# A change to a kernel

A Trainium2 kernel in raw Bass. Each change is traced through the code before it is run; then its result is given, and at the end why.

## The inputs

The reference program's inputs, by name, type and shape:

~~~text
x: float32 [4, 96, 64, 64]
L0_conv_ln_g: float32 [2, 96]
L0_conv_ln_b: float32 [2, 96]
L0_conv_in_w: float32 [2, 96, 384]
L0_conv_conv_w: float32 [2, 192, 4]
L0_conv_conv_b: float32 [2, 192]
L0_conv_xproj_w: float32 [2, 192, 38]
L0_conv_dt_w: float32 [2, 6, 192]
L0_conv_dt_b: float32 [2, 192]
L0_conv_A_log: float32 [2, 192, 16]
L0_conv_Dp: float32 [2, 192]
L0_conv_out_w: float32 [2, 192, 96]
L0_conv_gp_w: float32 [96, 96]
L0_conv_gp_b: float32 [96]
L0_conv_fus_w: float32 [96, 192]
L0_conv_fus_b: float32 [96]
L0_conv_bn_g: float32 [96]
L0_conv_bn_b: float32 [96]
L1_conv_in_w_a: float32 [192, 96]
L1_conv_conv_w_a: float32 [96, 1, 3, 3]
L1_conv_conv_b_a: float32 [96]
L1_conv_xproj_w_a: float32 [4, 22, 96]
L1_conv_dt_w_a: float32 [4, 96, 6]
L1_conv_dt_b_a: float32 [4, 96]
L1_conv_A_logs_a: float32 [384, 8]
L1_conv_Ds_a: float32 [384]
L1_conv_ln_g_a: float32 [96]
L1_conv_ln_b_a: float32 [96]
L1_conv_out_w_a: float32 [96, 96]
L1_conv_in_w_b: float32 [192, 96]
L1_conv_conv_w_b: float32 [96, 1, 3, 3]
L1_conv_conv_b_b: float32 [96]
L1_conv_xproj_w_b: float32 [4, 22, 96]
L1_conv_dt_w_b: float32 [4, 96, 6]
L1_conv_dt_b_b: float32 [4, 96]
L1_conv_A_logs_b: float32 [384, 8]
L1_conv_Ds_b: float32 [384]
L1_conv_ln_g_b: float32 [96]
L1_conv_ln_b_b: float32 [96]
L1_conv_out_w_b: float32 [96, 96]
L2_attn_w1: float32 [192, 96]
L2_attn_bn1_gamma: float32 [192]
L2_attn_bn1_beta: float32 [192]
L2_attn_bn1_mean: float32 [192]
L2_attn_bn1_var: float32 [192]
L2_attn_r: float32 [192, 192]
L2_attn_i: float32 [192, 192]
L2_attn_rb: float32 [192]
L2_attn_ib: float32 [192]
L2_attn_w2: float32 [96, 192]
L2_attn_bn2_gamma: float32 [96]
L2_attn_bn2_beta: float32 [96]
L2_attn_bn2_mean: float32 [96]
L2_attn_bn2_var: float32 [96]
L2_ffn_W1: float32 [384, 96]
L2_ffn_b1: float32 [384]
L2_ffn_W2: float32 [96, 384]
L2_ffn_b2: float32 [96]
L3_attn_Wqkv: float32 [96, 288]
L3_attn_bqkv: float32 [288]
L3_attn_Wff: float32 [96, 96]
L3_attn_bff: float32 [96]
L3_ffn_W1: float32 [384, 96]
L3_ffn_b1: float32 [384]
L3_ffn_W2: float32 [96, 384]
L3_ffn_b2: float32 [96]
~~~

## The kernel

This version passes the check below. Parts that the changes do not touch are left out, as marked.

~~~python
from contextlib import ExitStack
import numpy as np
import concourse.bass as bass
from concourse import mybir
F32 = mybir.dt.float32
BF16 = mybir.dt.bfloat16
F16 = mybir.dt.float16
F8 = mybir.dt.float8e5
ALU = mybir.AluOpType
ACT = mybir.ActivationFunctionType
C = 96
B = 4
HW = 64
L = HW * HW
T = 512
UNITS = B * L // T
EXP_LN = "natural_log_exp_and_others"
def wait(eng, semaphore, value):
    if isinstance(value, int) and value <= 0:
        return
    eng.wait_ge(semaphore, value)
class Phase:
    def __init__(self, nc, ctx, name):
        self.nc, self.ctx, self.name = nc, ctx, name
    def sb(self, name, shape, dt=F32):
        return self.ctx.enter_context(self.nc.sbuf_tensor(f"{self.name}_{name}", shape, dt))
    def ps(self, name, shape=(128, T), dt=F32):
# ... lines 28 to 34 stand in the diff
    HB = C // 32
    BLOCKS = 2 * HB
    G = BLOCKS * QUADS
    HG = G // 2
    RING_P = 16
    LAG = 2
    RING_H = 6
    RING_A = 4
    R = 6
    K = 4
    with nc.cleanup_on_exit(), ExitStack() as ctx:
# ... lines 46 to 58 left out
        w_out = p.sb("w_out", [C, 2, C])
        a_log = p.sb("a_log", [128, G])
        a_exp = p.sb("a_exp", [128, G])
        a_neg = p.sb("a_neg", [128, G])
        sel = p.sb("sel", [C, HB, 128])
        gather = p.sb("gather", [128, 32])
        mean_w = p.sb("mean_w", [C, C])
        eps = p.sb("eps", [C, 1])
        xin = p.sb("xin", [C, 2, T])
# ... lines 68 to 74 stand in the diff
        tails = p.sb("tails", [C, UNITS + B, K - 1])
        raw = p.sb("raw", [C, 4, T])
        xz = p.sb("xz", [C, 2, 4, T])
        xc, sz = xz[:, :, 0:2], xz[:, :, 2:4]
        sp_abs = p.sb("sp_abs", [C, 2, T])
# ... lines 80 to 86 stand in the diff
        prod = p.sb("prod", [128, RING_P, T])
# ... lines 88 to 96 stand in the diff
        pre = [p.ps(f"pre{k}") for k in range(2)]
        s_w = p.sem("w")
        s_set = p.sem("set")
        s_wconv = p.sem("wconv")
# ... lines 101 to 105 left out
        s_ln, s_rstd, s_xh, s_h, s_tail = p.sem("ln"), p.sem("rstd"), p.sem("xh"), p.sem("h"), p.sem("tail")
        s_xz, s_raw, s_silu = p.sem("xz"), p.sem("raw"), p.sem("silu")
        s_dd, s_sp = p.sem("dd"), p.sem("sp")
        s_spa, s_spe = p.sem("spa"), p.sem("spe")
# ... lines 110 to 116 stand in the diff
                                             p.sem("store"))
        NW = 14
        def dbx_bank(g):
            b, i = divmod(g, QUADS)
            return (u_rep if i == QUADS - 1 else dbx)[(b if i == QUADS - 1 else b + i) % 2]
        def bodies(eng, body):
            body(0, 0, True, True)
            body(1, 1, True, True)
            with eng.Fori(1, UNITS // 2 - 2) as i:
                body(2 * i, 0, True, True)
                body(2 * i + 1, 1, True, True)
            for n in range(UNITS - 4, UNITS):
                body(n, n % 2, n + 1 < UNITS, n + 2 < UNITS)
        block = ctx.enter_context(nc.Block())
        @block.sync
        def _(sp):
# ... lines 133 to 136 left out
            for dst, src in ((conv_b, "conv_b"), (dt_b, "dt_b"), (skip, "skip"), (ln_g, "ln_g"), (ln_b, "ln_b"),
                             (x_dt, "x_dt"), (w_dt, "w_dt"), (w_out, "w_out"), (a_log, "a_log"),
                             (sel, "sel"), (gather, "gather"),
                             (w_bc, "bc")):
                sp.dma_start(dst[:], w[src]).then_inc(s_w, 16)
            sp.dma_start(xin[:, 0], x_in[:, 0]).then_inc(s_xin[0], 16)
            sp.dma_start(xin[:, 1], x_in[:, 1]).then_inc(s_xin[1], 16)
            def spread_bc(v, done, landed):
                sp.wait_ge(s_bc, done)
                sp.dma_start(bc_rows[v], bc[:]).then_inc(s_bc_out, 16)
                sp.wait_ge(s_bc_out, landed)
                by_state = bc_rows[v].rearrange("(a n) t -> n a t", n=NB)
# ... lines 149 to 156 stand in the diff
                    wait(sp, s_mean, read)
                    sp.dma_start(xin[:, 1 - u], x_in[:, bass.ds(load, 1)].rearrange("c a t -> c (a t)")
                                 ).then_inc(s_xin[1 - u], 16)
                wait(sp, s_xo, last)
                sp.dma_start(xres[:, u], x_in[:, bass.ds(now, 1)].rearrange("c a t -> c (a t)")
                             ).then_inc(s_xres[u], 16)
                if not (isinstance(n, int) and n == 0):
                    wait(sp, s_xo, now)
                    sp.dma_start(x_out[:, bass.ds(last, 1)].rearrange("c a t -> c (a t)"), xo[:]
# ... lines 166 to 175 stand in the diff
            sp.wait_ge(s_store, 16 * UNITS)
        @block.tensor
        def _(pe):
            pe.wait_ge(s_w, 16 * NW)
            for half in range(2):
                if half:
                    pe.wait_ge(s_wd, 1)
                nc.tensor.matmul(y[:, 0:2 * C], x_dt[:, half * C:half * C + C], w_dt[:],
# ... lines 184 to 187 left out
            def mean(m, v):
                pe.wait_ge(s_xin[v], 16 * (m // 2 + 1) if isinstance(m, int) else 8 * (m - v) + 16)
                wait(pe, s_raw, 4 * m)
                nc.tensor.matmul(pre[0][0:C], mean_w[:], xin[:, v], start=True, stop=True).then_inc(s_mean, 1)
            def var(m, v):
                pe.wait_ge(s_sq, m + 1)
                pe.wait_ge(s_xm, m + 1)
                nc.tensor.matmul(pre[0][0:C], mean_w[:], sq[:], start=True, stop=True).then_inc(s_var, 1)
            def convolve(m, j, k):
                if k == 0:
                    pe.wait_ge(s_h, m + 1)
                    pe.wait_ge(s_tail, m + 1)
                    wait(pe, (s_relu, s_bc)[j], (2 * m - 1, m)[j])
                mm = nc.tensor.matmul(pre[1 - j][0:C], w_conv[:, k, j * C:j * C + C], h[:, k:k + T],
                                      start=(k == 0), stop=(k == K - 1))
                if k == K - 1:
                    mm.then_inc(s_xz, 1)
            def project_z(m, j):
                pe.wait_ge(s_raw, 4 * m + j + 1)
                nc.tensor.matmul(pre[1 - j][0:C], w_in[:, (2 + j) * C:(3 + j) * C], h[:, K - 1:K - 1 + T],
# ... lines 208 to 216 stand in the diff
                    last = nc.tensor.matmul(pre[1 - half][0:wide], w_proj[:, kh, at:at + wide],
# ... lines 218 to 239 stand in the diff
                g = HG * half + QUADS * (HB - 1) + i
                pe.wait_ge(s_prod, G * n + g + 1)
                for c in range(HB):
                    last = nc.tensor.matmul(y[32 * c:32 * c + 32], gather[:],
                                            prod[:, (G * u + HG * half + QUADS * c + i) % RING_P],
# ... lines 245 to 256 stand in the diff
                elif s >= 22:
                    project_z(m, s - 22)
# ... lines 259 to 269 stand in the diff
                        pe.wait_ge(s_scan, G * n + s + 1)
                        rep_input(u if b + 2 < BLOCKS else 1 - u, (b + 2) % BLOCKS)
                    if has_ahead:
# ... lines 273 to 280 stand in the diff
                    elif at + G - HG < QUADS and not (isinstance(n, int) and n == 0):
                        sum_quad(n - 1, 1 - u, 1, at + G - HG)
            for s in range(G):
                ahead_step(s, 0, 0)
            for s in range(G):
# ... lines 286 to 292 stand in the diff
            for i in range(QUADS - LAG, QUADS):
                sum_quad(UNITS - 1, 1, 1, i)
            project_out(UNITS - 1, 0)
            project_out(UNITS - 1, 1)
        @block.scalar
        def _(act):
            act.wait_ge(s_w, 16 * NW)
            nc.scalar.preload_act_table_set(EXP_LN)
            nc.scalar.activation(a_exp[:], a_log[:], ACT.Exp).then_inc(s_aexp, 1)
            act.wait_ge(s_aexp, 1)
            nc.scalar.mul(a_neg[:], a_exp[:], -1.0).then_inc(s_a, 1)
            for half in range(2):
                act.wait_ge(s_wd_ps, half + 1)
                nc.scalar.activation(w_proj[:, half, 0:2 * C], y[:, 0:2 * C], ACT.Copy).then_inc(s_wd, 1)
            act.wait_ge(s_set, 3)
# ... lines 308 to 317 stand in the diff
                wait(act, s_tail, m)
                nc.scalar.activation(h[:, K - 1:K - 1 + T], xh[:], ACT.Identity, bias=ln_b[:], scale=ln_g[:]
                                     ).then_inc(s_h, 1)
            def to_raw(m, j):
                act.wait_ge(s_xz, 4 * m + j + 1)
                wait(act, s_silu, m)
                if j < 2:
                    nc.scalar.activation(raw[:, j], pre[1 - j][0:C], ACT.Identity, bias=conv_b[:, j:j + 1]
                                         ).then_inc(s_raw, 1)
                else:
                    nc.scalar.activation(raw[:, j], pre[3 - j][0:C], ACT.Copy).then_inc(s_raw, 1)
            def silus(m, v):
                act.wait_ge(s_raw, 4 * m + 4)
                wait(act, s_ysk, 2 * (m - 1))
                wait(act, s_yg, 2 * (m - 1))
                nc.scalar.activation(xz[:, v], raw[:], ACT.Silu).then_inc(s_silu, 1)
                nc.scalar.preload_act_table_set(EXP_LN)
            def softplus_begin(m, half):
                act.wait_ge(s_dd, 2 * m + half + 1)
                wait(act, s_du, 3 * m)
                nc.scalar.activation(sp_abs[:, half], pre[1 - half][0:C], ACT.Abs, bias=dt_b[:, half:half + 1]
                                     ).then_inc(s_spa, 1)
                nc.scalar.activation(sp_relu[:, half], pre[1 - half][0:C], ACT.Relu, bias=dt_b[:, half:half + 1]
                                     ).then_inc(s_relu, 1)
            def softplus_end(m, half):
                act.wait_ge(s_spa, 2 * m + half + 1)
                nc.scalar.activation(sp_exp[:, half], sp_abs[:, half], ACT.Exp, scale=-1.0).then_inc(s_spe, 1)
                act.wait_ge(s_spe, 2 * m + half + 1)
                nc.scalar.activation(sp_ln[:, half], sp_exp[:, half], ACT.Ln, bias=1.0).then_inc(s_sp, 1)
            def copy_bc(m):
# ... lines 348 to 350 left out
                nc.scalar.activation(bc[:], pre[0][C:C + 2 * N], ACT.Copy).then_inc(s_bc, 1)
            def square(m):
                act.wait_ge(s_xm, m + 1)
                wait(act, s_var, m)
                nc.scalar.activation(sq[:], xm[:], ACT.Square).then_inc(s_sq, 1)
# ... lines 356 to 383 stand in the diff
                        nc.scalar.activation(carry[:, bass.ds(at, 1)], hs[:, (s - RING_A) % RING_H, T - 1:T], ACT.Copy
                                             ).then_inc(s_carry, 1)
                    if has_ahead:
                        ahead_step(s, n + 2)
                    if has_next:
# ... lines 389 to 397 left out
        def _(dve):
            nc.vector.memset(mean_w[:], 1.0 / C).then_inc(s_set, 1)
            nc.vector.memset(eps[:], 1e-5).then_inc(s_set, 1)
# ... lines 401 to 405 left out
            for k in range(K):
                last = nc.vector.tensor_tensor(w_conv[:, k], w_in[:, 0:2 * C], taps[:, k], ALU.mult)
            last.then_inc(s_wconv, 1)
            def centre(m, v):
                dve.wait_ge(s_mean, m + 1)
                wait(dve, s_xh, m)
                wait(dve, s_sq, m)
                nc.vector.tensor_tensor(xm[:], xin[:, v], pre[0][0:C], ALU.subtract).then_inc(s_xm, 1)
            def times_b(n, v, g):
                if g == 0:
                    dve.wait_ge(s_bc_rep, 64 * n + 64)
                b, i = divmod(g, QUADS)
                dve.wait_ge(s_rep_u, BLOCKS * n + b + 1)
                if i < QUADS - 1:
                    wait(dve, s_scan, G * n + g - (2, 2, 1)[i])
# ... lines 421 to 434 stand in the diff
                    if s + 1 < G:
                        times_b(n, u, s + 1)
                    elif has_next:
                        times_b(n + 1, 1 - u, 0)
                    dve.wait_ge(s_dA, G * n + s + 1)
                    dve.wait_ge(s_dbx, G * n + s + 1)
                    wait(dve, s_prod, G * n + s - RING_H + 1)
                    wait(dve, s_carry, G * n + s - RING_H + 1)
                    at = G * n + s
# ... lines 444 to 456 stand in the diff
            times_b(0, 0, 0)
            bodies(dve, body)
            add_skip(UNITS - 1, 1, 1)
            residual(UNITS - 1, 1)
        @block.gpsimd
        def _(pool):
# ... lines 463 to 469 left out
            def normalise(m):
                pool.wait_ge(s_rstd, m + 1)
                wait(pool, s_h, m)
# ... lines 473 to 487 stand in the diff
                    before = (s - RING_P) % G
                    wait(pool, s_red, 2 * QUADS * (n + (s - RING_P) // G) + QUADS * (before // HG) + before % QUADS + 1)
                    if s == 0:
# ... lines 491 to 513 stand in the diff
            for s in range(G):
                ahead_step(s, 1)
                next_step(s, 0, 0)
            bodies(pool, body)
            gate(UNITS - 1, 1, 1)
def fusion_phase(nc, name, x_orig, mamba, x_res, x_norm, w):
    CH = L // T
    P2 = HW + 2
    with nc.cleanup_on_exit(), ExitStack() as ctx:
# ... lines 523 to 531 left out
        eps = p.sb("eps", [C, 1])
        total = p.sb("total", [C, B])
        gp = p.sb("gp", [C, B])
        bias = p.sb("bias", [C, B])
# ... lines 536 to 538 left out
        scale = p.sb("scale", [C, 1])
# ... lines 540 to 551 left out
        acc = [p.ps(f"acc{k}") for k in range(4)]
        small = p.ps("small")
        small2 = p.ps("small2")
        s_w, s_x0, s_m, s_eps = p.sem("w"), [p.sem(f"x0{b}") for b in range(B)], [p.sem(f"m{b}") for b in range(B)], p.sem("eps")
        s_total, s_gp_ps, s_gp, s_b_ps, s_bias = (p.sem("total"), p.sem("gp_ps"), p.sem("gp"), p.sem("b_ps"),
                                                  p.sem("bias"))
        s_mm, s_ob, s_st, s_bn, s_ln, s_rs, s_scale, s_shift = (
            p.sem("mm"), p.sem("ob"), p.sem("st"), p.sem("bn"), p.sem("ln"), p.sem("rs"), p.sem("scale"),
# ... lines 560 to 563 left out
        s_norm, s_frame, s_out, s_zero = p.sem("norm"), p.sem("frame"), p.sem("out"), p.sem("zero")
        block = ctx.enter_context(nc.Block())
        @block.sync
        def _(sp):
# ... lines 568 to 574 left out
            for b in range(B):
                sp.wait_ge(s_res, b + 1)
                sp.dma_start(x_res[:, b], ob[:, b]).then_inc(s_out, 16)
# ... lines 578 to 580 left out
            sp.wait_ge(s_out, 16 * B)
# ... lines 582 to 600 left out
        def _(act):
# ... lines 602 to 604 left out
            nc.scalar.activation(gp[:], small[0:C, 0:B], ACT.Relu, bias=cols[:, 0:1], scale=1.0 / L).then_inc(s_gp, 1)
            act.wait_ge(s_b_ps, 1)
            nc.scalar.activation(bias[:], small[0:C, 0:B], ACT.Identity, bias=cols[:, 1:2]).then_inc(s_bias, 1)
# ... lines 608 to 615 left out
            nc.scalar.activation(ln[:], bn[:, 1:2], ACT.Ln, bias=eps[:]).then_inc(s_ln, 1)
            act.wait_ge(s_ln, 1)
            nc.scalar.activation(rs[:], ln[:], ACT.Exp, scale=-0.5).then_inc(s_rs, 1)
            act.wait_ge(s_shift, 1)
            for b in range(B):
                nc.scalar.activation(ob[:, b], ob[:, b], ACT.Identity, bias=shift[:], scale=scale[:]).then_inc(s_aff, 1)
            act.wait_ge(s_chain, 4)
            nc.scalar.activation(gln[:], gvar[:], ACT.Ln, bias=eps[:]).then_inc(s_gln, 1)
            act.wait_ge(s_gln, 1)
            nc.scalar.activation(grs[:], gln[:], ACT.Exp, scale=-0.5).then_inc(s_grs, 1)
            act.wait_ge(s_gsh, 1)
            act.wait_ge(s_zero, 1)
            for b in range(B):
                wait(act, s_frame, 16 * b)
                nc.scalar.activation(framed[:, 1:HW + 1, 1:HW + 1], ob[:, b].rearrange("c (y x) -> c y x", x=HW),
                                     ACT.Identity, bias=gsh[:, b:b + 1], scale=grs[:, b:b + 1]).then_inc(s_norm, 1)
# ... lines 632 to 635 left out
        def _(dve):
            nc.vector.memset(eps[:], 1e-5).then_inc(s_eps, 1)
# ... lines 638 to 648 left out
            nc.vector.tensor_tensor(scale[:], rs[:], cols[:, 2:3], ALU.mult).then_inc(s_scale, 1)
            dve.wait_ge(s_scale, 1)
            dve.wait_ge(s_bn, 1)
            nc.vector.tensor_tensor(tmp[:], bn[:, 0:1], scale[:], ALU.mult).then_inc(s_scale, 1)
            dve.wait_ge(s_scale, 2)
            nc.vector.tensor_tensor(shift[:], cols[:, 3:4], tmp[:], ALU.subtract).then_inc(s_shift, 1)
            for b in range(B):
                dve.wait_ge(s_aff, b + 1)
                nc.vector.tensor_tensor(ob[:, b], ob[:, b], x0[:, b], ALU.add).then_inc(s_res, 1)
# ... lines 658 to 663 left out
            nc.vector.tensor_tensor(gm2[:], gmv[:, :, 0], gmv[:, :, 0], ALU.mult).then_inc(s_chain, 1)
            dve.wait_ge(s_chain, 1)
            nc.vector.tensor_tensor(gsq[:], gm2[:], gmv[:, :, 1], ALU.add).then_inc(s_chain, 1)
# ... lines 667 to 669 left out
            nc.vector.tensor_tensor(gm2[:], gneg[:], gneg[:], ALU.mult).then_inc(s_scale, 1)
# ... lines 671 to 673 left out
            nc.vector.scalar_tensor_tensor(gsh[:], gneg[:], -1.0, grs[:], op0=ALU.mult, op1=ALU.mult).then_inc(s_gsh, 1)
def ss2d_phase(nc, name, x_in, x_out, bc_rows, w, residual=None):
    N = 8
    D = 4
    NB = 4
    BLOCKS = C // 32
    G = 2 * BLOCKS
    GC = D * G
# ... lines 682 to 684 left out
    ROWS = T // HW
    P2 = HW + 2
    RING_H = 6
    RING_P = 8
    LAG = 3
    RING_A = 4
    with nc.cleanup_on_exit(), ExitStack() as ctx:
# ... lines 692 to 702 left out
        w_out = p.sb("w_out", [C, C])
        a_log = p.sb("a_log", [128, GC])
        a_exp = p.sb("a_exp", [128, GC])
        a_neg = p.sb("a_neg", [128, GC])
        sel = p.sb("sel", [C, BLOCKS, 128])
        gather = p.sb("gather", [128, 32])
        mean_w = p.sb("mean_w", [C, C])
        eps = p.sb("eps", [C, 1])
        slab = p.sb("slab", [C, ROWS + 2, P2])
        zin = p.sb("zin", [C, ROWS, P2])
        xres = p.sb("xres", [C, T])
        xc = p.sb("xc", [C, 2 * L])
# ... lines 715 to 717 left out
        sp_ln = p.sb("sp_ln", [C, T])
        sp_relu = p.sb("sp_relu", [C, T])
        du = p.sb("du", [C, D, 2, T])
# ... lines 721 to 724 left out
        dA = p.sb("dA", [128, 4, T])
# ... lines 726 to 729 left out
        lnv = p.sb("lnv", [C, T])
        rstd = p.sb("rstd", [C, T])
        xh = p.sb("xh", [C, T])
        yn = p.sb("yn", [C, T])
        sz = p.sb("sz", [C, T])
        yg = p.sb("yg", [C, T])
        xo = p.sb("xo", [C, ROWS, P2])
        delta_rep = p.ps("delta_rep")
        u_rep = [p.ps(f"u_rep{k}") for k in range(2)]
        dbx_even = p.ps("dbx_even")
        y = [p.ps(f"y{k}", (C, T)) for k in range(2)]
        pre = [p.ps(f"pre{k}") for k in range(2)]
# ... lines 742 to 744 left out
        s_dd, s_spa, s_spe, s_sp, s_delta, s_du = (p.sem("dd"), p.sem("spa"), p.sem("spe"), p.sem("sp"),
                                                   p.sem("delta"), p.sem("du"))
        s_bc, s_bc_out, s_bc_rep = p.sem("bc"), p.sem("bc_out"), p.sem("bc_rep")
        s_relu, s_zr = p.sem("relu"), p.sem("zr")
        s_rep_d, s_rep_u, s_dA, s_dbx, s_scan, s_prod, s_carry, s_red = (
            p.sem("rep_d"), p.sem("rep_u"), p.sem("dA"), p.sem("dbx"), p.sem("scan"), p.sem("prod"),
            p.sem("carry"), p.sem("red"))
        s_acc = p.sem("acc")
        s_mean, s_xm, s_sq, s_var, s_ln, s_rstd, s_xh, s_yn = (
            p.sem("mean"), p.sem("xm"), p.sem("sq"), p.sem("var"), p.sem("ln"), p.sem("rstd"), p.sem("xh"),
            p.sem("yn"))
        s_zin, s_z, s_sz, s_yg, s_xres, s_out, s_xo, s_store = (
# ... lines 757 to 778 left out
        PRE = 3
# ... lines 780 to 800 left out
        def _(sp):
# ... lines 802 to 840 left out
            with sp.Fori(1, CH // 2) as i:
                for v in range(2):
                    at, done = values(sp, (2 * i + v) * ROWS * P2, 2 * i + v - 1)
# ... lines 844 to 848 left out
            def body(n, has_conv, has_out, has_next):
                if has_conv:
                    at, done = values(sp, (n + CH) // CH * P2 * P2 + (n + CH) % CH * ROWS * P2, n + CH)
                    sp.wait_ge(s_conv, done)
                    load_slab(at)
                if has_out:
                    f = n - CH
                    at, at_res, at_z, done, edge = values(
# ... lines 857 to 862 left out
                for k in range(D):
                    if has_next or k + PRE < D:
                        count, landed = values(sp, D * n + k + PRE + 1, 16 * (D * n + k + PRE + 1))
# ... lines 866 to 878 left out
            last = (B - 1) * P2 * P2 + P2
# ... lines 880 to 900 left out
        def _(pe):
# ... lines 902 to 908 left out
            def convolve(first, end, v=0, bank=pre[1]):
                for t in range(first, end):
                    dy, dx = divmod(t, 3)
                    last = nc.tensor.matmul(split(bank[0:C]), taps[:, t], slabs[v][:, dy:dy + ROWS, dx:dx + HW],
# ... lines 913 to 915 left out
            def project(m, k, image, r, all_rows):
                if k:
                    pe.wait_ge(s_xc, all_rows)
                nc.tensor.matmul(split(pre[0][0:C + 2 * N]), w_proj[:, k], by_direction(xc, image, r, k),
                                 start=True, stop=True).then_inc(s_dd, 1)
# ... lines 921 to 931 left out
            def project_out(f):
                pe.wait_ge(s_yg, f + 1)
                nc.tensor.matmul(pre[1][0:C], w_out[:], yg[:], start=True, stop=True).then_inc(s_out, 1)
            def rep_delta(k, c):
                nc.tensor.matmul(delta_rep[:], sel[:, c], du[:, k, 0], start=True, stop=True).then_inc(s_rep_d, 1)
# ... lines 937 to 939 left out
            def sum_half(j, k, i):
# ... lines 941 to 943 left out
                for c in range(BLOCKS):
                    last = nc.tensor.matmul(y[k % 2][32 * c:32 * c + 32], gather[:], prod[:, (G * k + 2 * c + i) % RING_P],
# ... lines 946 to 1073 left out
            def softplus_begin(j, k):
                act.wait_ge(s_dd, j + 1)
                wait(act, s_delta, j)
                nc.scalar.activation(sp_abs[:], pre[0][0:C], ACT.Abs, bias=dt_b[:, k:k + 1]).then_inc(s_spa, 1)
                nc.scalar.activation(sp_relu[:], pre[0][0:C], ACT.Relu, bias=dt_b[:, k:k + 1]).then_inc(s_relu, 1)
            def softplus_end(j):
                act.wait_ge(s_spa, j + 1)
                nc.scalar.activation(sp_exp[:], sp_abs[:], ACT.Exp, scale=-1.0).then_inc(s_spe, 1)
                act.wait_ge(s_spe, j + 1)
                nc.scalar.activation(sp_ln[:], sp_exp[:], ACT.Ln, bias=1.0).then_inc(s_sp, 1)
# ... lines 1084 to 1368 left out
        self.eps = p.sb("eps", [C, 1])
        self.xm = p.sb("xm", [C, RING, T])
        self.sq = p.sb("sq", [C, 2, T])
        self.lnv = p.sb("lnv", [C, 2, T])
        self.rstd = p.sb("rstd", [C, 2, T])
# ... lines 1374 to 1378 left out
        self.s_ln, self.s_rstd, self.s_xh = p.sem("ln"), p.sem("rstd"), p.sem("xh")
# ... lines 1380 to 1431 left out
def ffn_phase(nc, name, x_in, x_out, w):
    HID = 4 * C
    J = HID // 128
    HB = 4
# ... lines 1436 to 1442 left out
    with nc.cleanup_on_exit(), ExitStack() as ctx:
# ... lines 1444 to 1456 left out
        eps = p.sb("eps", [C, 1])
        xm = p.sb("xm", [C, RING_X, T])
        sq = p.sb("sq", [C, 3, T])
        lnv = p.sb("lnv", [C, 2, T])
        rstd = p.sb("rstd", [C, 2, T])
# ... lines 1462 to 1472 left out
        s_mean, s_xm, s_sq, s_var, s_ln, s_rstd, s_x8 = (
            p.sem("mean"), p.sem("xmset"), p.sem("sqset"), p.sem("var"), p.sem("ln"), p.sem("rstdset"), p.sem("x8set"))
        s_hid, s_sum, s_act = p.sem("hid"), p.sem("sum"), p.sem("act")
        s_h8, s_out, s_o16, s_y16, s_res, s_store = (
            p.sem("h8set"), p.sem("out"), p.sem("o16"), p.sem("y16set"), p.sem("res"), p.sem("store"))
# ... lines 1478 to 1576 left out
        def _(pool):
# ... lines 1578 to 1586 left out
            def add(n):
# ... lines 1588 to 1722 left out
        self.first = [p.ps(f"first{k}") for k in range(2)]
        self.second = [p.ps(f"second{k}") for k in range(2)]
        self.s_first, self.s_mid = p.sem("first"), p.sem("mid")
# ... lines 1726 to 1772 left out
def fourier_in_phase(nc, name, x_in, scratch, w):
    with nc.cleanup_on_exit(), ExitStack() as ctx:
# ... lines 1775 to 1781 left out
        eps = p.sb("eps1", [C + 1, 1])
        lnv = p.sb("lnw", [C + 1, HID2])
        rs = p.sb("rs", [C + 1, HID2])
        scale = p.sb("scale", [C + 1, HID2])
# ... lines 1786 to 1792 left out
        s_ln, s_rs, s_scale, s_w1a, s_real, s_bare = (p.sem("lnw"), p.sem("rsw"), p.sem("scalew"), p.sem("w1a"),
# ... lines 1794 to 1809 left out
        def _(pe):
# ... lines 1811 to 1815 left out
            def products(c, j, bank):
                b, n2 = c // NC8, c % NC8 * NC8 + 2 * j
                for k in range(2):
                    tokens = xn[:, b * L + n2 + k:(b + 1) * L:HW]
                    last = nc.tensor.matmul(bank[0:HW, k * HID2:(k + 1) * HID2], tokens, w1a[:],
# ... lines 1821 to 1856 left out
def fourier_mid_phase(nc, name, spectrum, scratch, w):
    RING = 3
    with nc.cleanup_on_exit(), ExitStack() as ctx:
# ... lines 1860 to 1868 left out
        def _(sp):
            def load(c):
# ... lines 1871 to 1887 left out
        def _(pe):
# ... lines 1889 to 1892 left out
            def products(c, j, bank):
                for k in range(2):
                    i = 2 * j + k
                    last = nc.tensor.matmul(bank[:, k * HID2:(k + 1) * HID2], mk[:, c % NC8 * NC8 + i],
# ... lines 1897 to 1903 left out
        def _(dve):
            def middle(pair, place, bank):
                nc.vector.tensor_scalar(place, bank, 0.0, None, op0=ALU.max).then_inc(dft.s_mid, 1)
            dft.vector(dve, middle)
def fourier_out_phase(nc, name, x_in, x_out, spectrum, w):
    RING = 3
    with nc.cleanup_on_exit(), ExitStack() as ctx:
# ... lines 1911 to 1916 left out
        eps = p.sb("eps", [C, 1])
        lnv = p.sb("lnv", [C, 1])
        rs = p.sb("rs", [C, 1])
        scale = p.sb("scale", [C, 1])
# ... lines 1921 to 1926 left out
        s_w, s_x, s_eps, s_ln, s_rs, s_scale, s_drop, s_shift = (
# ... lines 1928 to 1931 left out
        s_o_ps, s_o, s_res, s_out = p.sem("ops"), p.sem("oset"), p.sem("res"), p.sem("out")
        block = ctx.enter_context(nc.Block())
        @block.sync
        def _(sp):
            def load(c):
# ... lines 1937 to 1946 left out
            for b in range(B):
                sp.dma_start(x[:, b], x_in(b)).then_inc(s_x, 16)
            for c in range(RING, CHUNKS):
                load(c)
            for b in range(B):
                sp.wait_ge(s_res, NC8 * (b + 1))
                sp.dma_start(x_out(b), x[:, b]).then_inc(s_out, 16)
            sp.wait_ge(s_out, 16 * B)
        @block.tensor
        def _(pe):
            def inverse(c):
# ... lines 1958 to 1960 left out
                for i in range(NC8):
                    for h in range(2):
                        last = nc.tensor.matmul(y_ps[c % 2][h][0:C, i * HW:(i + 1) * HW],
                                                src[:, c % RING, i, h * C:(h + 1) * C],
                                                gn[:, c % NC8 * NC8 + i], start=True, stop=True)
                last.then_inc(s_y_ps, 1)
            def project(c):
                wait(pe, s_o, c - 1)
                for h in range(2):
                    pe.wait_ge(s_y[h], c + 1)
                    last = nc.tensor.matmul(o_ps[c % 2][0:C], w2[:, h], y[:, c % 2, h], start=(h == 0), stop=(h == 1))
                last.then_inc(s_o_ps, 1)
# ... lines 1973 to 1979 left out
        def _(act):
# ... lines 1981 to 1983 left out
            nc.scalar.activation(lnv[:], cols[:, 3:4], ACT.Ln, bias=eps[:]).then_inc(s_ln, 1)
            act.wait_ge(s_ln, 1)
            nc.scalar.activation(rs[:], lnv[:], ACT.Exp, scale=-0.5).then_inc(s_rs, 1)
# ... lines 1987 to 1992 left out
            for c in range(CHUNKS):
# ... lines 1994 to 1997 left out
                nc.scalar.activation(o[:, c % 2], o_ps[c % 2][0:C], ACT.Identity, bias=shift[:], scale=scale[:]
                                     ).then_inc(s_o, 1)
        @block.vector
        def _(dve):
            nc.vector.memset(eps[:], 1e-5).then_inc(s_eps, 1)
            dve.wait_ge(s_rs, 1)
            dve.wait_ge(s_w, 48)
            nc.vector.tensor_tensor(scale[:], rs[:], cols[:, 0:1], ALU.mult).then_inc(s_scale, 1)
            dve.wait_ge(s_scale, 1)
            nc.vector.tensor_tensor(drop[:], cols[:, 2:3], scale[:], ALU.mult).then_inc(s_drop, 1)
# ... lines 2008 to 2015 left out
            for c in range(CHUNKS):
# ... lines 2017 to 2021 left out
                nc.vector.tensor_tensor(xs, xs, o[:, c % 2].rearrange("c (n m) -> c n m", m=HW), ALU.add
                                        ).then_inc(s_res, 1)
def conv_attn_hybrid(nc, x_units, x_images, out, w):
    def scratch(name, *shape):
        return nc.dram_tensor(name, shape, F32, kind="Internal").ap()
    seq = [scratch(f"seq{i}", C, UNITS, T) for i in range(2)]
    hybrid = scratch("hybrid", C, B, L)
    normed = scratch("normed", C, B, (HW + 2) ** 2)
# ... lines 2030 to 2040 stand in the diff
    fourier_in_phase(nc, "fin", lambda b: tokens[0][:, b], by_n2, w["fourier"])
    fourier_mid_phase(nc, "fmid", by_n2, by_k1, w["fourier"])
    fourier_out_phase(nc, "fout", lambda b: tokens[0][:, b], lambda b: tokens[1][:, b], by_k1, w["fourier"])
    ffn_phase(nc, "ffn2", lambda b: tokens[1][:, b], lambda b: tokens[2][:, b], w["ffn2"])
    attention_phase(nc, "attn", lambda b: tokens[2][:, b], lambda b: tokens[3][:, b], w["attn"])
    ffn_phase(nc, "ffn3", lambda b: tokens[3][:, b], lambda b: out[b], w["ffn3"])
def _blocks():
    sel = np.zeros((C, C // 32, 128), np.float32)
    gather = np.zeros((128, 32), np.float32)
    for p in range(128):
        gather[p, p % 32] = 1
        for c in range(C // 32):
            sel[32 * c + p % 32, c, p] = 1
    return sel, gather
def _layout(inputs):
# ... lines 2056 to 2058 left out
    for i in range(2):
        q = {k[len("L0_conv_"):]: v[i] for k, v in inputs.items() if k.startswith("L0_conv_") and v.shape[0] == 2}
        xp = q["xproj_w"]
        sel, gather = _blocks()
        phases[f"mamba{i}"] = {
# ... lines 2064 to 2066 left out
            "x_dt": xp[:, :6].T, "w_dt": q["dt_w"], "w_out": q["out_w"].reshape(2, C, C).transpose(1, 0, 2),
            "a_log": q["A_log"].reshape(6, 32, 4, 4).transpose(3, 1, 0, 2).reshape(128, 24),
            "bc": xp[:, 6:38].reshape(2, C, 32).transpose(1, 0, 2),
            "sel": sel, "gather": gather}
# ... lines 2071 to 2075 left out
    for s in "ab":
        q = {k[len("L1_conv_"):-2]: v for k, v in inputs.items() if k.startswith("L1_conv_") and k.endswith("_" + s)}
        xp = q["xproj_w"]
        sel, gather = _blocks()
        phases[f"scan_{s}"] = {
# ... lines 2081 to 2084 left out
            "x_dt": xp[:, :6].transpose(1, 0, 2), "w_dt": q["dt_w"].transpose(2, 0, 1), "w_out": q["out_w"].T,
            "a_log": q["A_logs"].reshape(4, 3, 32, 2, 4).transpose(4, 2, 0, 1, 3).reshape(128, 24), "sel": sel, "gather": gather}
# ... lines 2087 to 2110 left out
def kernel(**inputs):
# ... lines 2112 to 2121 left out
    x_units, x_images = dram("x_units", units), dram("x_images", images)
# ... lines 2123 to 2127 left out
~~~

## The check

Each version is built for the chip and then run in the instruction-level simulator with its race detector on. The run must end, and the outputs must be finite and agree with the reference within bounds. A version can fail by a data race, a semaphore race, a deadlock, NaN or inf, wrong values, a read of memory that it has not written, or a refusal by the build. The simulator fills memory that was never written with NaN and refuses most reads of bytes that still belong to an earlier tile.

## Change 1, to the kernel above

~~~diff
--- before.py
+++ after.py
@@ -28,7 +28,7 @@
         return self.ctx.enter_context(self.nc.psum_tensor(f"{self.name}_{name}", list(shape), dt))
     def sem(self, name):
         return self.nc.alloc_semaphore(f"{self.name}_{name}")
-def mamba_phase(nc, name, x_in, x_out, bc_rows, w):
+def mamba_phase(nc, name, x_in, x_out, bc_rows, delta_rows, w):
     N = 16
     NB = 4
     QUADS = N // NB
@@ -68,7 +68,6 @@
         xres = p.sb("xres", [C, 2, T])
         xm = p.sb("xm", [C, T])
         sq = p.sb("sq", [C, T])
-        lnv = p.sb("lnv", [C, T])
         rstd = p.sb("rstd", [C, T])
         xh = p.sb("xh", [C, T])
         h = p.sb("h", [C, K - 1 + T])
@@ -80,7 +79,9 @@
         sp_exp = p.sb("sp_exp", [C, 2, T])
         sp_ln = p.sb("sp_ln", [C, 2, T])
         sp_relu = p.sb("sp_relu", [C, 2, T])
-        du = p.sb("du", [C, 2, 2, 2, T])
+        delta = p.sb("delta", [C, 2, T])
+        du = p.sb("du", [C, 2, 2, T])
+        delta_rep = p.sb("delta_rep", [128, 2, BLOCKS, T])
         bc = p.sb("bc", [2 * N, T])
         BC_rep = p.sb("BC_rep", [128, 2, 2 * QUADS, T])
         hs = p.sb("hs", [128, RING_H, T])
@@ -88,9 +89,8 @@
         dA = p.sb("dA", [128, 4, T])
         carry = p.sb("carry", [128, (UNITS + B) * G])
         ysk = p.sb("ysk", [C, 2, T])
-        yg = p.sb("yg", [C, 2, T])
         xo = p.sb("xo", [C, T])
-        delta_rep = p.ps("delta_rep")
+        out_ps = p.ps("out_ps", (C, T))
         u_rep = [p.ps(f"u_rep{k}") for k in range(2)]
         dbx = [p.ps(f"dbx{k}") for k in range(2)]
         y = p.ps("y", (C, T))
@@ -110,7 +110,7 @@
         s_relu = p.sem("relu")
         s_bc, s_bc_out, s_bc_rep = p.sem("bc"), p.sem("bc_out"), p.sem("bc_rep")
         s_du = p.sem("du")
-        s_rep_d, s_rep_u, s_dA = p.sem("rep_d"), p.sem("rep_u"), p.sem("dA")
+        s_delta_out, s_rep_d, s_rep_u, s_dA = p.sem("delta_out"), p.sem("rep_d"), p.sem("rep_u"), p.sem("dA")
         s_dbx, s_scan, s_prod, s_carry, s_red = (p.sem("dbx"), p.sem("scan"), p.sem("prod"),
                                                  p.sem("carry"), p.sem("red"))
         s_ysk, s_yg, s_out, s_xo, s_store = (p.sem("ysk"), p.sem("yg"), p.sem("out"), p.sem("xo"),
@@ -149,8 +149,18 @@
                 for k in range(NB):
                     sp.dma_start(BC_rep[32 * k:32 * k + 32, v], by_state[k].unsqueeze(0).broadcast_to([32, 2 * QUADS, T])
                                  ).then_inc(s_bc_rep, 16)
+            def spread_delta(v, done, landed):
+                sp.wait_ge(s_du, done)
+                sp.dma_start(delta_rows[v].rearrange("h c t -> c h t"), delta[:]).then_inc(s_delta_out, 16)
+                sp.wait_ge(s_delta_out, landed)
+                for half in range(2):
+                    by_block = delta_rows[v, half].rearrange("(b c) t -> c b t", c=32)
+                    for k in range(NB):
+                        sp.dma_start(delta_rep[32 * k:32 * k + 32, v, HB * half:HB * half + HB], by_block
+                                     ).then_inc(s_rep_d, 16)
             def body(n, u, has_next, has_ahead):
-                load, last, read, done, landed = (sp.snap(v) for v in (n + 3, n - 1, n + 2, n + 2, 16 * n + 32))
+                load, last, read, done, landed, summed = (
+                    sp.snap(v) for v in (n + 3, n - 1, n + 2, n + 2, 16 * n + 32, 3 * n + 5))
                 now = sp.snap(n)
                 if not (isinstance(n, int) and n + 3 >= UNITS):
                     wait(sp, s_xm, read)
@@ -166,10 +176,12 @@
                                  ).then_inc(s_store, 16)
                 if has_next:
                     spread_bc(1 - u, done, landed)
+                    spread_delta(1 - u, summed, landed)
             sp.wait_ge(s_xm, 1)
             sp.wait_ge(s_mean, 1)
             sp.dma_start(xin[:, 0], x_in[:, 2]).then_inc(s_xin[0], 16)
             spread_bc(0, 1, 16)
+            spread_delta(0, 2, 16)
             bodies(sp, body)
             sp.wait_ge(s_xo, UNITS)
             sp.dma_start(x_out[:, UNITS - 1], xo[:]).then_inc(s_store, 16)
@@ -208,9 +220,7 @@
                                  start=True, stop=True).then_inc(s_xz, 1)
             def project(m, v, half, has_ahead=False):
                 pe.wait_ge(s_silu, m + 1)
-                if half == 0:
-                    wait(pe, s_xo, m - 1)
-                elif has_ahead:
+                if half and has_ahead:
                     pe.wait_ge(s_ln, m + 2)
                 at, wide = (C, C + 2 * N) if half else (0, C)
                 for kh in range(2):
@@ -218,22 +228,15 @@
                                             xc[:, v, kh], start=(kh == 0), stop=(kh == 1))
                 last.then_inc(s_dd, 1)
             def project_out(n, kh):
-                if kh == 0 and isinstance(n, int) and n == UNITS - 1:
-                    pe.wait_ge(s_xo, n)
-                elif kh == 0 and isinstance(n, int) and n == UNITS - 2:
-                    pe.wait_ge(s_relu, 2 * n + 3)
-                elif kh == 0:
-                    pe.wait_ge(s_raw, 4 * n + 11)
+                if kh == 0:
+                    wait(pe, s_xo, n)
                 pe.wait_ge(s_yg, 2 * n + kh + 1)
-                mm = nc.tensor.matmul(pre[1][0:C], w_out[:, kh], yg[:, kh], start=(kh == 0), stop=(kh == 1))
+                mm = nc.tensor.matmul(out_ps[:], w_out[:, kh], ysk[:, kh], start=(kh == 0), stop=(kh == 1))
                 if kh == 1:
                     mm.then_inc(s_out, 1)
-            def replicate(bank, v, what, b):
-                return nc.tensor.matmul(bank[:], sel[:, b % HB], du[:, v, what, b // HB], start=True, stop=True)
-            def rep_delta(v, b):
-                replicate(delta_rep, v, 0, b).then_inc(s_rep_d, 1)
             def rep_input(v, b):
-                replicate(u_rep[b % 2], v, 1, b).then_inc(s_rep_u, 1)
+                nc.tensor.matmul(u_rep[b % 2][:], sel[:, b % HB], du[:, v, b // HB], start=True, stop=True
+                                 ).then_inc(s_rep_u, 1)
             def sum_quad(n, u, half, i):
                 if i == 0:
                     wait(pe, s_ysk, 2 * n + half)
@@ -245,12 +248,12 @@
                                             start=(i == 0), stop=(i == QUADS - 1))
                 last.then_inc(s_red, 1)
             def next_step(s, m, v, has_ahead):
-                if 8 <= s < 10:
-                    project(m, v, s - 8, has_ahead)
+                if 9 <= s < 11:
+                    project(m, v, s - 9, has_ahead)
             def ahead_step(s, m, v):
                 if s == 1:
                     mean(m, v)
-                elif s == 5:
+                elif s == 6:
                     var(m, v)
                 elif 14 <= s < 22:
                     convolve(m, (s - 14) // K, (s - 14) % K)
@@ -259,11 +262,6 @@
             def body(n, u, has_next, has_ahead):
                 for s in range(G):
                     b = s // QUADS
-                    if s % QUADS == 1 and (b + 1 < BLOCKS or has_next):
-                        if b + 1 == BLOCKS:
-                            pe.wait_ge(s_du, 3 * n + 5)
-                        pe.wait_ge(s_dA, G * n + QUADS * (b + 1))
-                        rep_delta(u if b + 1 < BLOCKS else 1 - u, (b + 1) % BLOCKS)
                     if s % QUADS == QUADS - 1 and (b + 2 < BLOCKS or has_next):
                         if b + 2 == BLOCKS:
                             pe.wait_ge(s_du, 3 * n + 6)
@@ -273,8 +271,8 @@
                         ahead_step(s, n + 2, u)
                     if has_next:
                         next_step(s, n + 1, 1 - u, has_ahead)
-                    if s in (4, 6) and not (isinstance(n, int) and n == 0):
-                        project_out(n - 1, (s - 4) // 2)
+                    if s in (7, 8) and not (isinstance(n, int) and n == 0):
+                        project_out(n - 1, s - 7)
                     at = s - LAG - QUADS * (HB - 1)
                     if at >= 0 and at % HG < QUADS:
                         sum_quad(n, u, at // HG, at % HG)
@@ -286,7 +284,6 @@
                 ahead_step(s, 1, 1)
                 next_step(s, 0, 0, True)
             pe.wait_ge(s_du, 3)
-            rep_delta(0, 0)
             for b in range(2):
                 rep_input(0, b)
             bodies(pe, body)
@@ -308,10 +305,10 @@
             act.wait_ge(s_a, 1)
             def rsqrt(m):
                 act.wait_ge(s_var, m + 1)
-                nc.scalar.activation(lnv[:], pre[0][0:C], ACT.Ln, bias=eps[:]).then_inc(s_ln, 1)
+                wait(act, s_xh, m)
+                nc.scalar.activation(rstd[:], pre[0][0:C], ACT.Ln, bias=eps[:]).then_inc(s_ln, 1)
                 act.wait_ge(s_ln, m + 1)
-                wait(act, s_xh, m)
-                nc.scalar.activation(rstd[:], lnv[:], ACT.Exp, scale=-0.5).then_inc(s_rstd, 1)
+                nc.scalar.activation(rstd[:], rstd[:], ACT.Exp, scale=-0.5).then_inc(s_rstd, 1)
             def affine(m):
                 act.wait_ge(s_xh, m + 1)
                 wait(act, s_xz, 4 * m)
@@ -356,28 +353,29 @@
             def next_step(s, m, v):
                 if s < 3 and not (s == 0 and isinstance(m, int) and m == 1):
                     to_raw(m, s + 1)
-                elif s == 6:
+                elif s == 5:
                     silus(m, v)
-                elif 10 <= s < 12:
-                    softplus_begin(m, s - 10)
-                elif s == 12:
+                elif 11 <= s < 13:
+                    softplus_begin(m, s - 11)
+                elif s == 13:
                     copy_bc(m)
-                elif 13 <= s < 15:
-                    softplus_end(m, s - 13)
+                elif 14 <= s < 16:
+                    softplus_end(m, s - 14)
             def ahead_step(s, m):
-                if s == 3:
+                if s == 6:
                     square(m)
-                elif s == 8:
+                elif s == 9:
                     rsqrt(m)
-                elif s == 15:
+                elif s == 13:
                     affine(m)
                 elif s == 21:
                     to_raw(m, 0)
             def body(n, u, has_next, has_ahead):
                 for s in range(G):
-                    act.wait_ge(s_rep_d, BLOCKS * n + s // QUADS + 1)
+                    if s in (0, HG):
+                        act.wait_ge(s_rep_d, 128 * n + 64 + 64 * (s // HG))
                     wait(act, s_scan, G * n + s - 3)
-                    nc.scalar.activation(dA[:, s % RING_A], delta_rep[:], ACT.Exp, scale=a_neg[:, s:s + 1]
+                    nc.scalar.activation(dA[:, s % RING_A], delta_rep[:, u, s // QUADS], ACT.Exp, scale=a_neg[:, s:s + 1]
                                          ).then_inc(s_dA, 1)
                     if s >= RING_A or not (isinstance(n, int) and n == 0):
                         at = G * (n + B) + s - RING_A
@@ -421,14 +419,14 @@
                 nc.vector.tensor_tensor(dbx_bank(g)[:], u_rep[b % 2][:], BC_rep[:, v, i], ALU.mult).then_inc(s_dbx, 1)
             def add_skip(n, u, half):
                 dve.wait_ge(s_red, 2 * QUADS * n + QUADS * (half + 1))
-                wait(dve, s_yg, 2 * n + half - 1)
+                wait(dve, s_out, n)
                 nc.vector.scalar_tensor_tensor(ysk[:, half], xc[:, u, half], skip[:, half:half + 1], y[:],
                                                op0=ALU.mult, op1=ALU.add).then_inc(s_ysk, 1)
             def residual(n, u):
                 dve.wait_ge(s_out, n + 1)
                 dve.wait_ge(s_xres[u], 16 * (n // 2 + 1) if isinstance(n, int) else 8 * (n - u) + 16)
                 wait(dve, s_store, 16 * n)
-                nc.vector.tensor_tensor(xo[:], pre[1][0:C], xres[:, u], ALU.add).then_inc(s_xo, 1)
+                nc.vector.tensor_tensor(xo[:], out_ps[:], xres[:, u], ALU.add).then_inc(s_xo, 1)
             def body(n, u, has_next, has_ahead):
                 first = isinstance(n, int) and n == 0
                 for s in range(G):
@@ -444,13 +442,13 @@
                     nc.vector.tensor_tensor_scan(hs[:, s % RING_H], dA[:, s % RING_A],
                                                  dbx_bank(s)[:], carry[:, bass.ds(at, 1)], op0=ALU.mult, op1=ALU.add
                                                  ).then_inc(s_scan, 1)
-                    if s == 3 and not first:
+                    if s == 4 and not first:
                         add_skip(n - 1, 1 - u, 1)
-                    if s == 15:
+                    if s == 16:
                         add_skip(n, u, 0)
-                    if s == 7 and not first:
+                    if s == 11 and not first:
                         residual(n - 1, 1 - u)
-                    if s == 2 and has_ahead:
+                    if s == 3 and has_ahead:
                         centre(n + 2, u)
             centre(0, 0)
             centre(1, 1)
@@ -473,15 +471,15 @@
                 pool.tensor_tensor(xh[:], xm[:], rstd[:], ALU.mult).then_inc(s_xh, 1)
             def add_softplus(m, v, half):
                 pool.wait_ge(s_sp, 2 * m + half + 1)
-                wait(pool, s_rep_u, BLOCKS * (m - 1))
-                pool.tensor_tensor(du[:, v, 0, half], sp_relu[:, half], sp_ln[:, half], ALU.add).then_inc(s_du, 1)
+                wait(pool, s_delta_out, 16 * m)
+                pool.tensor_tensor(delta[:, half], sp_relu[:, half], sp_ln[:, half], ALU.add).then_inc(s_du, 1)
             def input_times_delta(m, v):
                 pool.wait_ge(s_du, 3 * m + 2)
-                pool.tensor_tensor(du[:, v, 1], du[:, v, 0], xc[:, v], ALU.mult).then_inc(s_du, 1)
+                wait(pool, s_rep_u, BLOCKS * (m - 1))
+                pool.tensor_tensor(du[:, v], delta[:], xc[:, v], ALU.mult).then_inc(s_du, 1)
             def gate(n, u, half):
                 pool.wait_ge(s_ysk, 2 * n + half + 1)
-                wait(pool, s_out, n)
-                pool.tensor_tensor(yg[:, half], ysk[:, half], sz[:, u, half], ALU.mult).then_inc(s_yg, 1)
+                pool.tensor_tensor(ysk[:, half], ysk[:, half], sz[:, u, half], ALU.mult).then_inc(s_yg, 1)
             def body(n, u, has_next, has_ahead):
                 for s in range(G):
                     pool.wait_ge(s_scan, G * n + s + 1)
@@ -491,23 +489,23 @@
                         pool.wait_ge(s_bc_rep, 64 * n + 64)
                     pool.tensor_tensor(prod[:, (G * u + s) % RING_P], hs[:, s % RING_H], BC_rep[:, u, QUADS + s % QUADS],
                                        ALU.mult).then_inc(s_prod, 1)
-                    if s == 3 and not (isinstance(n, int) and n == 0):
+                    if s == 5 and not (isinstance(n, int) and n == 0):
                         gate(n - 1, 1 - u, 1)
-                    if s == 16:
+                    if s == 17:
                         gate(n, u, 0)
                     if has_ahead:
                         ahead_step(s, n + 2)
                     if has_next:
                         next_step(s, n + 1, 1 - u)
             def ahead_step(s, m):
-                if s == 9:
+                if s == 10:
                     normalise(m)
                 elif s == 13:
                     tail(m)
             def next_step(s, m, v):
                 if 14 <= s < 16:
                     add_softplus(m, v, s - 14)
-                elif s == 17:
+                elif s == 16:
                     input_times_delta(m, v)
             for s in range(G):
                 ahead_step(s, 0)
@@ -2030,11 +2028,12 @@
     scanned = scratch("scanned", C, B, (HW + 2) ** 2)
     bc_rows = scratch("bc_rows", 4, 16, T)
     bc_units = scratch("bc_units", 2, 32, T)
+    delta_units = scratch("delta_units", 2, 2, C, T)
     tokens = [scratch(f"tokens{i}", C, B, L) for i in range(4)]
     by_n2 = scratch("by_n2", B, 2 * HW, HW, HID2)
     by_k1 = scratch("by_k1", B, 2 * HW, HW, HID2)
-    mamba_phase(nc, "mamba0", x_units, seq[0], bc_units, w["mamba0"])
-    mamba_phase(nc, "mamba1", seq[0], seq[1], bc_units, w["mamba1"])
+    mamba_phase(nc, "mamba0", x_units, seq[0], bc_units, delta_units, w["mamba0"])
+    mamba_phase(nc, "mamba1", seq[0], seq[1], bc_units, delta_units, w["mamba1"])
     fusion_phase(nc, "fusion", x_images, seq[1], hybrid, normed, w["fusion"])
     ss2d_phase(nc, "scan_a", normed, scanned, bc_rows, w["scan_a"])
     ss2d_phase(nc, "scan_b", scanned, tokens[0], bc_rows, w["scan_b"], hybrid)
~~~

### Trace

1. Hunks in order.
- Signature gains `delta_rows`.
- `lnv` goes. `du` shrinks to `[C, 2, 2, T]`. SBUF `delta` and `delta_rep [128, 2, BLOCKS, T]` arrive, and `yg` goes. PSUM `delta_rep` becomes `out_ps`.
- Semaphore `s_delta_out` is new, and `s_rep_d` is now incremented by DMA.
- Sync: `spread_delta`, once in the prologue and once per body with `has_next`.
- Tensor: `project` loses its `s_xo` wait, `project_out` goes to `out_ps` from `ysk`, `rep_delta` is removed, and steps move.
- Scalar: `rsqrt` works in place in `rstd`, steps move, and dA reads SBUF with `s_rep_d` waits at s = 0 and 12.
- Vector: `add_skip` waits `s_out`, `residual` reads `out_ps`, and steps move.
- Pool: `delta`, `du[:, v]`, in-place `gate`, and steps move.
- Top level: DRAM `delta_units [2, 2, C, T]` is passed to both phases.

2. Space. With T = 512 and fp32, a `[.., T]` row is 2048 bytes.
Printed buffers: xin 4096, xres 4096, xm/sq/rstd/xh 8192, h 2060, tails 432, raw 8192, xz 16384, four sp buffers 16384, delta 4096, du 8192, delta_rep 24576, bc 2048, BC_rep 32768, hs 12288, prod 32768, dA 8192, carry 3456, ysk 4096, xo 2048. These total 194364.
Small printed ones: w_out 768, a_* 288, sel 1536, gather 128, mean_w 384, eps 4. Subtotal 197472.
The weights declared in left-out lines, judged from their uses (w_in 1536, w_conv 3072, taps 3072, w_proj 1792, x_dt and w_dt about 1536, w_bc 256, columns), come to about 11300, giving about 208800. The usable space is about 208 KiB. It probably fits, but the hidden lines keep this from being exact.
PSUM: out_ps, u_rep×2, dbx×2, y, pre×2 make eight banks, which fits.

3. Can `project` into pre[1] overwrite live data without the `s_xo` wait? `residual` no longer reads pre[1]. Its earlier contents are convolution 0 and `project_z(0)`, read by `to_raw`. `silus` waits `s_raw` 4m+4 and `project` waits `s_silu` m+1, so both were read. The next `convolve(n+2, 0)` waits `s_relu` 2n+3, the half-0 Relu of unit n+1. Closed.

4. Is pre[0] safe with the moved steps? `mean(n+2)` at s=1 waits `s_raw` 4(n+2). `var` at s=6 waits `s_xm` and `s_sq`. `project` half 1 at s=10 waits `s_ln` n+3, produced by `rsqrt(n+2)` at scalar s=9. `convolve` j=1 waits `s_bc`. The new in-place `rstd` Ln waits `s_xh` m, and Exp waits `s_ln` m+1. Closed.

5. The ysk/out_ps chain. `add_skip(n-1, .., 1)` at s=4 waits `s_red` 8n, whose last sums occur at tensor s=0 and 1 (at+12 = s+2, so i = 2, 3). `gate` on Pool at s=5 waits `s_ysk`, and `project_out` at s=7, 8 waits `s_yg`. `residual` at s=11 waits `s_out` n. The next overwrite of `ysk`, `add_skip(n, u, 0)` at s=16, waits `s_out` n, so the matmuls over unit n-1 have finished. out_ps is protected by `wait(pe, s_xo, n)`. Closed, and no instruction here waits on a later one.

6. Can scalar, tensor and Pool form a cycle? Scalar s=5 `silus(n+1)` waits `s_yg` 2n, given by Pool s=5, which needs scan 5. dA for s=5 is issued before `silus`, so scan 5 can run. Tensor s=6 `var` waits scalar s=6, which comes after. The rep_input for block 2 was issued at tensor s=3, so `times_b(8)` is not held. Pool s=16 forms `du`, and tensor s=19 waits `s_du` 3n+6. No cycle.

7. The delta write and spill. For m=1, `add_softplus` waits `s_delta_out` 16, the landed spill of unit 0. For m=31 it waits 496, after 31 spills. The old `delta` was also read by `input_times_delta(m-1)`; `softplus_begin(m)` waits `s_du` 3m, which covers that. `du[:, v]` waits `s_rep_u` 6(m-1). The spill itself waits `s_du`: 2 in the prologue, 3n+5 later, the second add of unit n+1 in each case. The read-back waits `s_delta_out` 16n+32. Shapes: `by_block` is [32, 3, T], and the destination is 32 partitions by 3 blocks by T. Closed.

8. Reuse of delta_rep slot v for unit m against dA of unit m-2: the spill depends on `softplus_end(m)`, at scalar s=14 and 15 of unit m-1. That queue is strict FIFO and lies after every dA of unit m-2. The DRAM rows of m-2 were fully read too, since scalar had waited 128(m-1) at s=12 of unit m-2. Closed.

9. Does the `s_rep_d` wait identify the data read? The increments come from eight DMAs per unit: `for half in range(2)` with `for k in range(NB)`, each `.then_inc(s_rep_d, 16)`. No wait stands between half 0's four DMAs and half 1's four. Scalar waits `128 * n + 64 + 64 * (s // HG)`.
For n=0, s=0 the threshold is 64, and for s=12 it is 128. For n=1 they are 192 and 256; for n=31, 4032 and 4096. The even thresholds (128, 256, ...) name all DMAs so far and are sound. The 64, 192, ... thresholds name half of eight transfers in flight together.

10. Could queue order save that threshold? All are issued from sync. The Trainium skill's DMA page states that completion is not FIFO per issuing engine, and that when two DMAs in flight share a semaphore, a threshold can pass on the later one's engine completions before the earlier has landed. Here three half-0 DMAs (48) plus one half-1 DMA (16) make 64, or mixed single increments do. Scalar then reads `delta_rep[:, u, 0]` while, for example, some of partitions 96–127 are unwritten. Is there another wait on the path? `dA` at s=0 waits only `s_rep_d` and `s_scan` G*n-3, and neither `s_scan` nor `s_bc_rep` covers these DMAs. The suspicion stands: different increments can meet this wait.

11. Is that the same pattern as the passing `s_bc_rep`? There the wait is 64n+64 with four DMAs per unit, so it requires the full batch. The loads of `xin` and `xres` use separate semaphores per slot. The half-batch threshold is new with this change.

12. Ranking. The wait at 128n+64 is faulty from the first unit, and no other line orders it. The wait is ambiguous whatever timing a run takes, and the unordered read of `delta_rep` is its consequence. Space is close but appears to fit, and the moved steps show no cycle. The forecast is a semaphore race on `s_rep_d`; a data-race report on the same bytes is the nearest alternative.

Verdict before the run: it fails with a semaphore race (chance of passing: 12 in 100).

### Result

The version failed with a semaphore race.

~~~text
SemaphoreRace: Activation (I-1171) waits for semaphore $133 mamba0_rep_d >= 64, which can be met by SP (I-81) (incremented it to 16), SP (I-82) (incremented it to 32), SP (I-83) (incremented it to 48), SP (I-84) (incremented it to 64) and also by SP (I-85) (incremented it to 80), SP (I-86) (incremented it to 96), SP (I-87) (incremented it to 112), SP (I-88) (incremented it to 128): on hardware the wait may pass after either.
~~~

## Trying a fix

Steps 9 and 10 of the trace found this. The Activation wait for 64 on `mamba0_rep_d` is the one at n = 0, s = 0; I-81 to I-84 are half 0's four DMAs and I-85 to I-88 half 1's. A full-batch count of `128 * n + 128`, waited at s = 0, identifies all the data without another semaphore.

~~~diff
--- before.py
+++ after.py
@@ -373,6 +373,6 @@
             def body(n, u, has_next, has_ahead):
                 for s in range(G):
-                    if s in (0, HG):
-                        act.wait_ge(s_rep_d, 128 * n + 64 + 64 * (s // HG))
+                    if s == 0:
+                        act.wait_ge(s_rep_d, 128 * n + 128)
                     wait(act, s_scan, G * n + s - 3)
                     nc.scalar.activation(dA[:, s % RING_A], delta_rep[:, u, s // QUADS], ACT.Exp, scale=a_neg[:, s:s + 1]
~~~

Unit n's wait now counts all eight of its DMAs. Unit n+1's DMAs follow `softplus_end(n + 1)` at s = 14 and 15, after this wait, so none can stand in. The wait needs half 1 sooner, but its spill depends only on the previous body's Pool adds, so no cycle arises. Slot reuse stays ordered and no space is added. What remains is a second fault in the moved steps or left-out lines, hidden by the early stop. Chance of passing: 82 in 100.

The patched version passed the check.

The pass confirms that the full count ends the race. The patch cures the fault but orders more than needed: `dA` of half 0 now also waits for half 1's DMAs, an overlap given up. The forecast's "depends only on" is false: the sync queue also waits on `s_bc`, `s_bc_out` and `s_xo` before the spill. None of these waits on the next body, so no cycle follows. The patched version was not run on a chip.

## Why change 1 failed

The deciding rule comes from the DMA page of the Trainium skill: DMAs in flight on one semaphore can fill each other's count, so only a threshold that counts all of them says that any one has landed. Before the change, one TensorE matmul per block filled `delta_rep` and incremented `s_rep_d` by 1, and matmuls complete in program order, so each count named one block. By that page a chip could read stale `delta_rep` bytes; that was not run.

The trace in hindsight. The forecast was right: steps 9 and 10 decided the case and hold. Recounting the printed buffers gives 194364 and 197472, as step 2 has, and the thresholds 192, 256, 4032 and 4096 also hold. Step 2 rested partly on left-out declarations. The patched version keeps the same buffers and moved steps, and its pass settles for the simulator the doubts about space, cycles, `ysk` reuse and the pre banks. No second fault showed.

To carry over. When a change makes one batch of DMAs increment one semaphore and adds a wait for part of that batch, check whether the remaining DMAs' increments are ordered after that wait, or after the increments that it counts. If they are ordered after neither, the partial count identifies no particular transfer: wait for the full batch, give each separately awaited group its own semaphore, or put a wait between the groups.
